# A change to a kernel

A Trainium2 kernel in Tile for eight cores. Each change is traced through the code before it is run; then its result is given, and at the end why.

## The inputs

From the reference program:

~~~python
kernel_name = 'mk_sandwich_d1_jaxref_r4_ddfb4d'
~~~

The reference program's inputs, by name, type and shape, before any split over the cores:

~~~text
L0_attn_hidden_states: bfloat16 [16, 512, 256]
L0_attn_ln_gamma: bfloat16 [256]
L0_attn_ln_beta: bfloat16 [256]
L0_attn_W_qkv: bfloat16 [768, 256]
L0_attn_b_qkv: bfloat16 [768]
L0_attn_W_out: bfloat16 [256, 256]
L0_attn_b_out: bfloat16 [256]
L0_ffn_router_kernel_DE: bfloat16 [256, 8]
L0_ffn_kernel_gating_EDF: bfloat16 [8, 256, 512]
L0_ffn_kernel_up_EDF: bfloat16 [8, 256, 512]
L0_ffn_kernel_down_EFD: bfloat16 [8, 512, 256]
~~~

## The kernel

This version passes the check below.

~~~python
from contextlib import ExitStack
import concourse.bass as bass
from concourse import mybir
from concourse.masks import make_identity
F = mybir.ActivationFunctionType
A = mybir.AluOpType
BF = mybir.dt.bfloat16
F32 = mybir.dt.float32
I32 = mybir.dt.int32
X = mybir.AxisListType.X
ET = mybir.EngineType
PSUM = bass.MemoryType.PSUM
EPS = 1e-5
SAFE = 310.0
def input_shard_spec():
    return {"L0_attn_hidden_states": (("core_a", "core_b", "hbm"), None, None)}
def rsqrt(nc, pool, v, n, name):
    sh = pool.tile([128, n], I32, name=name + "_sh")
    y = pool.tile([128, n], F32, name=name + "_y")
    t = pool.tile([128, n], F32, name=name + "_t")
    nc.vector.tensor_single_scalar(sh[:], v.bitcast(I32), 1, A.arith_shift_right)
    nc.vector.tensor_scalar(y[:].bitcast(I32), sh[:], -1.0, float(0x5F3759DF), A.mult, A.add)
    for _ in range(2):
        nc.vector.tensor_tensor(t[:], y[:], y[:], A.mult)
        nc.vector.scalar_tensor_tensor(t[:], t[:], -0.5, v, A.mult, A.mult)
        nc.vector.scalar_tensor_tensor(y[:], t[:], 1.5, y[:], A.add, A.mult)
    return y
def weave(streams):
    left = [[iter(s), n, 0] for s, n in streams]
    while left:
        one = min(left, key=lambda z: (z[2] + 1) / z[1])
        try:
            next(one[0])
            one[2] += 1
        except StopIteration:
            left.remove(one)
def kernel(tc, ins, outs):
    nc = tc.nc
    x_in = ins["L0_attn_hidden_states"]
    out = outs[0]
    with ExitStack() as es:
        cst = es.enter_context(tc.tile_pool(name="cst", bufs=1))
        wk = es.enter_context(tc.tile_pool(name="wk", bufs=2))
        pp = es.enter_context(tc.tile_pool(name="pp", bufs=1, space=PSUM))
        def ps(tag, bufs, shape, dt=F32):
            return pp.tile(shape, dt, tag=tag, bufs=bufs, name=tag)
        def rot(shape, dt=F32):
            n = 1
            for k in shape[1:]:
                n *= k
            w = 1024 if dt == F32 else 2048
            whole = ps("s", 3, [128, w], dt)
            t = whole[:, 0:n]
            if len(shape) == 3:
                t = t.rearrange("p (a b) -> p a b", a=shape[1])
            elif len(shape) == 4:
                t = t.rearrange("p (a b c) -> p a b c", a=shape[1], b=shape[2])
            return t
        sbig = rot
        ctp = lambda shape, dt=F32: ps("ct", 1, shape, dt)
        yp = lambda shape, dt=F32: ps("y", 1, shape, dt)
        x = cst.tile([128, 8, 256], BF, name="x")
        xf = x_in.rearrange("b s h -> (b s) h").rearrange("(t p) h -> p t h", p=128)
        wq = cst.tile([128, 6, 256], BF, name="wq")
        wqv = ins["L0_attn_W_qkv"].rearrange("(t p) h -> p t h", p=128)
        nc.sync.dma_start(out=x[:, 0:4, :], in_=xf[:, 0:4, :])
        nc.scalar.dma_start(out=wq[:], in_=wqv)
        nc.sync.dma_start(out=x[:, 4:8, :], in_=xf[:, 4:8, :])
        idb = cst.tile([128, 128], BF, name="idb")
        make_identity(nc, idb[:])
        io = cst.tile([128, 1], I32, name="io")
        nc.gpsimd.iota(io[:], pattern=[[0, 1]], base=0, channel_multiplier=1)
        idf = cst.tile([128, 128], F32, name="idf")
        make_identity(nc, idf[:])
        ones = cst.tile([1, 128], BF, name="ones")
        nc.gpsimd.memset(ones[:], 1.0)
        gb = cst.tile([128, 2, 2], BF, name="gb")
        bqp = cst.tile([128, 8], BF, name="bqp")
        bv = cst.tile([128, 2], BF, name="bv")
        rt = cst.tile([128, 2, 8], BF, name="rt")
        bo = cst.tile([1, 256], BF, name="bo")
        nc.vector.memset(bqp[:], 0.0)
        bqv = ins["L0_attn_b_qkv"]
        with nc.allow_non_contiguous_dma(reason="small vectors"):
            nc.scalar.dma_start(out=gb[:, 0, :], in_=ins["L0_attn_ln_gamma"].rearrange("(c p) -> p c", p=128))
            nc.scalar.dma_start(out=gb[:, 1, :], in_=ins["L0_attn_ln_beta"].rearrange("(c p) -> p c", p=128))
            for g in range(4):
                nc.sync.dma_start(
                    out=bqp[32 * g : 32 * g + 16, :],
                    in_=bqv[0:512].rearrange("(t g d) -> g d t", g=4, d=16)[g],
                )
            nc.gpsimd.dma_start(out=bv[:], in_=bqv[512:768].rearrange("(c p) -> p c", p=128))
            nc.gpsimd.dma_start(out=rt[:], in_=ins["L0_ffn_router_kernel_DE"].rearrange("(c p) e -> p c e", p=128))
        nc.gpsimd.dma_start(out=bo[:], in_=ins["L0_attn_b_out"][None, :])
        wo = cst.tile([128, 2, 256], BF, name="wo")
        nc.sync.dma_start(out=wo[:], in_=ins["L0_attn_W_out"].rearrange("(t p) h -> p t h", p=128))
        wg = cst.tile([128, 8, 2, 512], BF, name="wg")
        wu = cst.tile([128, 8, 2, 512], BF, name="wu")
        wd = cst.tile([128, 8, 4, 256], BF, name="wd")
        for e in range(8):
            nc.sync.dma_start(out=wg[:, e], in_=ins["L0_ffn_kernel_gating_EDF"][e].rearrange("(c p) f -> p c f", p=128))
            nc.sync.dma_start(out=wu[:, e], in_=ins["L0_ffn_kernel_up_EDF"][e].rearrange("(c p) f -> p c f", p=128))
            nc.sync.dma_start(out=wd[:, e], in_=ins["L0_ffn_kernel_down_EFD"][e].rearrange("(c p) f -> p c f", p=128))
        io2 = cst.tile([128, 1], I32, name="io2")
        nc.vector.tensor_single_scalar(io2[:], io[:], 31, A.bitwise_and)
        bko = cst.tile([128, 1], F32, name="bko")
        nc.vector.tensor_scalar(bko[:], io2[:], 16.0, None, A.is_equal)
        grp = cst.tile([128, 1], I32, name="grp")
        nc.vector.tensor_single_scalar(grp[:], io[:], 5, A.arith_shift_right)
        low = cst.tile([128, 1], F32, name="low")
        nc.vector.tensor_scalar(low[:], io2[:], 16.0, None, A.is_lt)
        sel = cst.tile([128, 32], BF, name="sel")
        nc.vector.memset(sel[:], 0.0)
        for g in range(4):
            nc.vector.tensor_scalar(sel[:, g : g + 1], grp[:], float(g), low[:, 0:1], A.is_equal, A.mult)
        gbf = cst.tile([128, 2, 2], F32, name="gbf")
        nc.gpsimd.tensor_copy(gbf[:], gb[:])
        bqf = cst.tile([128, 8], F32, name="bqf")
        nc.gpsimd.tensor_copy(bqf[:], bqp[:])
        rtf = cst.tile([128, 2, 8], F32, name="rtf")
        nc.gpsimd.tensor_copy(rtf[:], rt[:])
        nc.gpsimd.tensor_scalar(bqf[:, 4:8], bqf[:, 4:8], bko[:, 0:1], None, A.add)
        wT = cst.tile([128, 2, 8, 4, 32], BF, name="wT")
        nc.vector.memset(wT[:, :, :, :, 16:32], 0.0)
        wvT = cst.tile([128, 2, 256], BF, name="wvT")
        woT = cst.tile([128, 2, 256], BF, name="woT")
        QT = cst.tile([128, 4, 1024], BF, name="QT")
        KT = cst.tile([128, 4, 1024], BF, name="KT")
        va = cst.tile([128, 8, 16, 32], BF, name="va")
        nc.gpsimd.memset(va[:, :, :, 17:32], 0.0)
        nc.gpsimd.memset(va[:, :, :, 16:17], 1.0)
        for c in range(2):
            p = sbig([128, 6, 128], BF)
            for o in range(6):
                nc.tensor.transpose(p[:, o, :], wq[:, o, 128 * c : 128 * c + 128], idb[:])
            nc.scalar.activation(
                wT[:, c, :, :, 0:16],
                p[:, 0:4, :].rearrange("p o (t g s) -> p (o t) g s", g=4, s=16),
                F.Copy,
            )
            nc.scalar.activation(wvT[:, c, :].rearrange("p (o s) -> p o s", o=2), p[:, 4:6, :], F.Copy)
        st = cst.tile([128, 8, 6], F32, name="st")
        mv = cst.tile([128, 8, 2], F32, name="mv")
        xn = cst.tile([128, 8, 256], BF, name="xn")
        xa = cst.tile([128, 8, 256], F32, name="xa")
        xnT = cst.tile([128, 2, 1024], BF, name="xnT")
        btot = cst.tile([128, 256], F32, name="btot")
        flags = cst.tile([1, 2], I32, name="flags")
        def ln1(b):
            t0 = 4 * b
            for t in range(t0, t0 + 4):
                nc.vector.bn_stats(st[:, t, :], x[:, t, :])
                nc.vector.bn_aggr(mv[:, t, :], st[:, t, :])
            ve = cst.tile([128, 4], F32, name=f"ve{b}")
            nc.vector.tensor_scalar(ve[:], mv[:, t0 : t0 + 4, 1], 1.0 + EPS, EPS * EPS, A.mult, A.add)
            r12 = rsqrt(nc, cst, ve[:], 4, f"r12{b}")
            for i in range(4):
                t = t0 + i
                nc.vector.tensor_scalar(xn[:, t, :], x[:, t, :], mv[:, t, 0:1], r12[:, i : i + 1], A.subtract, A.mult)
        def xa_of(b):
            v1 = cst.tile([128, 4], F32, name=f"v1{b}")
            nc.vector.tensor_scalar_add(v1[:], mv[:, 4 * b : 4 * b + 4, 1], EPS)
            r1 = rsqrt(nc, cst, v1[:], 4, f"r1{b}")
            for i in range(4):
                t = 4 * b + i
                nc.gpsimd.tensor_scalar(xa[:, t, :], x[:, t, :], mv[:, t, 0:1], r1[:, i : i + 1], A.subtract, A.mult)
                nc.gpsimd.tensor_tensor(xa[:, t, :], xa[:, t, :], btot[:], A.add)
        def qkv(b):
            sl = slice(512 * b, 512 * b + 512)
            for c in range(2):
                p = rot([128, 512], BF)
                for t in range(4):
                    nc.tensor.transpose(p[:, 128 * t : 128 * t + 128], xn[:, 4 * b + t, 128 * c : 128 * c + 128], idb[:])
                nc.scalar.activation(
                    xnT[:, c, sl], p[:], F.Identity, bias=gbf[:, 1, c : c + 1], scale=gbf[:, 0, c : c + 1]
                )
            yield
            nqk = ctp([128, 512]), yp([128, 512])
            for t in range(4):
                for k in range(2):
                    p = rot([128, 512])
                    for c in range(2):
                        nc.tensor.matmul(
                            p[:], wT[:, c, 4 * k + t].rearrange("p g s -> p (g s)"), xnT[:, c, sl], start=(c == 0), stop=(c == 1)
                        )
                    sq = wk.tile([128, 512], BF, name="sq")
                    bias = bqf[:, 4 * k + t : 4 * k + t + 1]
                    if k == 0:
                        nc.scalar.activation(QT[:, t, sl], p[:], F.Identity, bias=bias)
                        nc.vector.tensor_tensor(sq[:], QT[:, t, sl], QT[:, t, sl], A.mult)
                    else:
                        nc.vector.tensor_scalar_add(KT[:, t, sl], p[:], bias)
                        nc.scalar.activation(sq[:], p[:], F.Square, bias=bias)
                    nc.tensor.matmul(nqk[k][32 * t : 32 * t + 32, :], sel[:], sq[:], start=True, stop=True, tile_position=(0, 32 * t))
                    yield
            mm = wk.tile([128, 2], F32, name="mm")
            for k in range(2):
                nc.vector.tensor_reduce(mm[:, k : k + 1], nqk[k][:], X, A.max)
            nc.vector.tensor_tensor(mm[:, 0:1], mm[:, 0:1], mm[:, 1:2], A.mult)
            pm = rot([128, 128])
            nc.tensor.transpose(pm[0:1, :], mm[:, 0:1], idf[:])
            m1 = wk.tile([1, 1], F32, name="m1")
            nc.vector.tensor_reduce(m1[:], pm[0:1, :], X, A.max)
            nc.vector.tensor_scalar(flags[:, b : b + 1], m1[:], SAFE * SAFE, None, A.is_gt)
            yield
            for kp in range(2):
                p = rot([128, 2, 256])
                for j in range(2):
                    kt = 2 * kp + j
                    for c in range(2):
                        nc.tensor.matmul(
                            p[:, j, :], xnT[:, c, 512 * b + 128 * kt : 512 * b + 128 * kt + 128], wvT[:, c, :],
                            start=(c == 0), stop=(c == 1), skip_group_check=True,
                        )
                nc.scalar.activation(
                    va[:, 4 * b + 2 * kp : 4 * b + 2 * kp + 2, :, 0:16], p[:].rearrange("p j (h d) -> p j h d", d=16), F.Copy
                )
                yield
        def guard(b):
            sl = slice(512 * b, 512 * b + 512)
            unsafe = nc.values_load(flags[0:1, b : b + 1], engines=[ET.PE, ET.DVE], min_val=0, max_val=1)
            with tc.If(unsafe > 0):
                for qt in range(4):
                    q0 = 512 * b + 128 * qt
                    for t in range(4):
                        nm = wk.tile([128, 128], BF, name="nm")
                        nc.vector.memset(nm[:], 0.0)
                        for g in range(4):
                            p = rot([128, 512])
                            nc.tensor.matmul(
                                p[:], QT[32 * g : 32 * g + 16, t, q0 : q0 + 128], KT[32 * g : 32 * g + 16, t, sl], start=True, stop=True
                            )
                            nc.vector.tensor_reduce(nm[:, 32 * g + 16 : 32 * g + 17], p[:], X, A.max, negate=True)
                        pt = rot([128, 128], BF)
                        nc.tensor.transpose(pt[:], nm[:], idb[:])
                        nc.vector.tensor_tensor(QT[:, t, q0 : q0 + 128], QT[:, t, q0 : q0 + 128], pt[:], A.add)
        x1 = xa
        res = cst.tile([128, 8, 256], BF, name="res")
        st8 = {}
        def attn(i):
            b, q0 = i // 2, 256 * i
            cts = wk.tile([128, 4, 256], BF, name="cts")
            pend = []
            def av():
                ct, t, kp, pts = pend.pop(0)
                for j in range(2):
                    for g in range(4):
                        nc.tensor.matmul(
                            ct[32 * g : 32 * g + 32, t % 2, :],
                            va[:, 4 * b + 2 * kp + j, 4 * t + g, :],
                            pts[g // 2][:, g % 2, j, :],
                            start=(kp == 0 and j == 0 and t % 2 == 0),
                            stop=(kp == 1 and j == 1),
                            skip_group_check=True,
                            tile_position=(0, 32 * g),
                        )
                if t % 2 == 1 and kp == 1:
                    nc.scalar.activation(cts[:, t - 1 : t + 1, :], ct[:], F.Copy)
            ct = None
            for t in range(4):
                for kp in range(2):
                    pts = []
                    for gp in range(2):
                        s = sbig([128, 2, 2, 256])
                        for j in range(2):
                            k0 = 512 * b + 128 * (2 * kp + j)
                            for gg in range(2):
                                g = 2 * gp + gg
                                nc.tensor.matmul(
                                    s[:, gg, j, :], KT[32 * g : 32 * g + 32, t, k0 : k0 + 128],
                                    QT[32 * g : 32 * g + 32, t, q0 : q0 + 256], start=True, stop=True,
                                )
                        pt = wk.tile([128, 2, 2, 256], BF, name="pt", bufs=6)
                        nc.scalar.activation(pt[:], s[:], F.Exp, scale=0.25)
                        pts.append(pt)
                        if gp == 0 and pend:
                            av()
                        yield
                    if t % 2 == 0 and kp == 0:
                        ct = ctp([128, 2, 256])
                    pend.append((ct, t, kp, pts))
            av()
            st8[i] = cts
        def post(i):
            cts = st8.pop(i)
            ctx = wk.tile([128, 2, 16, 16], BF, name="ctx")
            p = rot([128, 2, 16, 32], BF)
            for q in range(2):
                for t in range(4):
                    nc.tensor.transpose(
                        p[:, q, 4 * t : 4 * t + 4, :].rearrange("p h d -> p (h d)"), cts[:, t, 128 * q : 128 * q + 128], idb[:]
                    )
            rc = wk.tile([128, 2, 16], F32, name="rc")
            nc.vector.reciprocal(rc[:], p[:, :, :, 16])
            nc.vector.tensor_tensor(ctx[:], p[:, :, :, 0:16], rc[:].unsqueeze(3).to_broadcast([128, 2, 16, 16]), A.mult)
            yield
            p = rot([128, 2, 2, 128], BF)
            for c in range(2):
                for q in range(2):
                    nc.tensor.transpose(p[:, c, q, :], ctx[:, q, 8 * c : 8 * c + 8, :].rearrange("p h d -> p (h d)"), idb[:])
            cT = wk.tile([128, 2, 2, 128], BF, name="cT")
            nc.vector.tensor_copy(cT[:], p[:])
            yield
            po = rot([128, 2, 256])
            for q in range(2):
                for c in range(2):
                    nc.tensor.matmul(po[:, q, :], cT[:, c, q, :], woT[:, c, :], start=(c == 0), stop=(c == 1), skip_group_check=True)
            tt_ = wk.tile([128, 2, 256], F32, name="tt_")
            nc.vector.tensor_tensor(tt_[:], po[:], xa[:, 2 * i : 2 * i + 2, :], A.add)
            yield
            def stats(src, nm):
                m = wk.tile([128, 2, 2], F32, name=nm + "m")
                s6 = wk.tile([128, 2, 6], F32, name=nm + "s")
                for q in range(2):
                    nc.vector.bn_stats(s6[:, q, :], src[:, q, :])
                    nc.vector.bn_aggr(m[:, q, :], s6[:, q, :])
                v = wk.tile([128, 2], F32, name=nm + "v")
                nc.vector.tensor_scalar_add(v[:], m[:, :, 1], EPS)
                return m, rsqrt(nc, wk, v[:], 2, nm + "r")
            st8["stats"] = stats
            m, r = stats(tt_, "la")
            for q in range(2):
                nc.vector.tensor_scalar(tt_[:, q, :], tt_[:, q, :], m[:, q, 0:1], r[:, q : q + 1], A.subtract, A.mult)
            x1b = x1[:, 2 * i : 2 * i + 2, :]
            nc.vector.tensor_tensor(x1b, tt_[:], x[:, 2 * i : 2 * i + 2, :], A.add)
            yield
            m, r = stats(x1b, "lb")
            xf2 = wk.tile([128, 2, 256], F32, name="xf2", bufs=1)
            for q in range(2):
                nc.vector.tensor_scalar(xf2[:, q, :], x1[:, 2 * i + q, :], m[:, q, 0:1], r[:, q : q + 1], A.subtract, A.mult)
            yield
            p = rot([128, 2, 256])
            for q in range(2):
                for c in range(2):
                    nc.tensor.transpose(p[:, c, 128 * q : 128 * q + 128], xf2[:, q, 128 * c : 128 * c + 128], idf[:])
            xTf = wk.tile([128, 2, 256], F32, name="xTf", bufs=1)
            nc.vector.tensor_copy(xTf[:], p[:])
            xT = wk.tile([128, 2, 256], BF, name="xT", bufs=4)
            nc.scalar.activation(xT[:], p[:], F.Copy)
            yield
            pl = rot([128, 2, 8])
            for q in range(2):
                for c in range(2):
                    nc.tensor.matmul(
                        pl[:, q, :], xTf[:, c, 128 * q : 128 * q + 128], rtf[:, c, :], start=(c == 0), stop=(c == 1), skip_group_check=True
                    )
            lg = wk.tile([128, 2, 8], F32, name="lg")
            nc.vector.tensor_copy(lg[:], pl[:])
            m8 = wk.tile([128, 2, 8], F32, name="m8")
            for q in range(2):
                nc.vector.max(m8[:, q, :], lg[:, q, :])
            yield
            ngl = wk.tile([128, 2, 8], F32, name="ngl")
            nc.vector.tensor_tensor(ngl[:], lg[:], m8[:, :, 0:1].to_broadcast([128, 2, 8]), A.subtract)
            ex = wk.tile([128, 2, 8], F32, name="ex")
            nc.scalar.activation(ex[:], ngl[:], F.Exp)
            dd = wk.tile([128, 2, 2], F32, name="dd")
            nc.vector.tensor_tensor(dd[:, :, 0], m8[:, :, 1], m8[:, :, 0], A.subtract)
            e2 = wk.tile([128, 2], F32, name="e2")
            nc.scalar.activation(e2[:], dd[:, :, 0], F.Exp)
            sm = wk.tile([128, 2], F32, name="sm")
            nc.vector.tensor_reduce(sm[:], ex[:], X, A.add)
            rs = wk.tile([128, 2], F32, name="rs")
            nc.vector.reciprocal(rs[:], sm[:])
            nc.vector.scalar_tensor_tensor(dd[:, :, 1], e2[:], 1.0, rs[:], A.subtract, A.mult)
            ed = wk.tile([128, 2], F32, name="ed")
            nc.scalar.activation(ed[:], dd[:, :, 1], F.Exp)
            yield
            w1 = wk.tile([128, 2, 1], F32, name="w1")
            nc.vector.tensor_scalar(w1[:, :, 0], ed[:], 1.0, 2.0, A.add, A.mult)
            nc.vector.reciprocal(w1[:], w1[:])
            w2 = wk.tile([128, 2, 1], F32, name="w2")
            nc.vector.tensor_scalar(w2[:], w1[:], -1.0, 0.5, A.mult, A.add)
            o1 = wk.tile([128, 2, 8], F32, name="o1")
            o2 = wk.tile([128, 2, 8], F32, name="o2")
            wts = wk.tile([128, 2, 8], BF, name="wts", bufs=4)
            bc = lambda a: a.to_broadcast([128, 2, 8])
            nc.vector.tensor_tensor(o1[:], lg[:], bc(m8[:, :, 0:1]), A.is_equal)
            nc.vector.tensor_tensor(o2[:], lg[:], bc(m8[:, :, 1:2]), A.is_equal)
            nc.vector.tensor_tensor(o1[:], o1[:], bc(w1[:]), A.mult)
            nc.vector.tensor_tensor(o2[:], o2[:], bc(w2[:]), A.mult)
            nc.vector.tensor_tensor(wts[:], o1[:], o2[:], A.add)
            yield
            st8[("f", i)] = (xT, wts)
        def ffn(i):
            xT, wts = st8.pop(("f", i))
            y = yp([128, 2, 256])
            xw = {}
            def weigh(e2):
                p = rot([128, 2, 256])
                for ee in range(2):
                    e = 2 * e2 + ee
                    for q in range(2):
                        nc.tensor.matmul(
                            p[:, ee, 128 * q : 128 * q + 128], wts[:, q, e : e + 1].to_broadcast([128, 128]), idb[:], start=True, stop=True
                        )
                wbc = wk.tile([128, 2, 256], BF, name="wbc")
                nc.scalar.activation(wbc[:], p[:], F.Copy)
                for ee in range(2):
                    xw[2 * e2 + ee] = w = wk.tile([128, 2, 256], BF, name="xw", bufs=4)
                    nc.gpsimd.tensor_tensor(w[:], xT[:], wbc[:, ee : ee + 1, :].to_broadcast([128, 2, 256]), A.mult)
            weigh(0)
            for e in range(8):
                if e % 2 == 0 and e < 6:
                    weigh(e // 2 + 1)
                hh = wk.tile([128, 4, 256], BF, name="hh")
                for fp in range(2):
                    pgu = rot([128, 2, 2, 256])
                    pg, pu = pgu[:, 0], pgu[:, 1]
                    for w, src, p in ((wg, xT[:], pg), (wu, xw[e], pu)):
                        for ff in range(2):
                            f = 2 * fp + ff
                            for c in range(2):
                                nc.tensor.matmul(
                                    p[:, ff, :], w[:, e, c, 128 * f : 128 * f + 128], src[:, c, :],
                                    start=(c == 0), stop=(c == 1), skip_group_check=True,
                                )
                    th = wk.tile([128, 2, 256], BF, name="th")
                    nc.scalar.activation(th[:], pg[:], F.Tanh, scale=0.5)
                    a_ = wk.tile([128, 2, 256], BF, name="a_")
                    nc.vector.scalar_tensor_tensor(a_[:], th[:], 1.0, pg[:], A.add, A.mult)
                    nc.vector.tensor_tensor(hh[:, 2 * fp : 2 * fp + 2, :], a_[:], pu[:], A.mult)
                    yield
                for q in range(2):
                    for f in range(4):
                        nc.tensor.matmul(
                            y[:, q, :], hh[:, f, 128 * q : 128 * q + 128], wd[:, e, f, :],
                            start=(e == 0 and q == 0 and f == 0), stop=(e == 7 and f == 3), skip_group_check=True,
                        )
                yield
            m, r = st8["stats"](y, "lc")
            t_ = wk.tile([128, 2, 256], F32, name="yn", bufs=1)
            for q in range(2):
                nc.vector.tensor_scalar(t_[:, q, :], y[:, q, :], m[:, q, 0:1], r[:, q : q + 1], A.subtract, A.mult)
                nc.vector.tensor_tensor(res[:, 2 * i + q, :], t_[:, q, :], x1[:, 2 * i + q, :], A.add)
            yield
        def run(g):
            for _ in g:
                pass
        ln1(0)
        run(qkv(0))
        for c in range(2):
            p = rot([128, 2, 128], BF)
            for o in range(2):
                nc.tensor.transpose(p[:, o, :], wo[:, o, 128 * c : 128 * c + 128], idb[:])
            nc.vector.tensor_copy(woT[:, c, :].rearrange("p (o s) -> p o s", o=2), p[:])
        guard(0)
        def misc():
            ln1(1)
            yield
            pb = rot([128, 256])
            for c in range(2):
                nc.tensor.matmul(pb[0:1, :], bv[:, c : c + 1], woT[:, c, :], start=(c == 0), stop=False)
            nc.tensor.matmul(pb[0:1, :], ones[0:1, 0:1], bo[:], start=False, stop=True)
            bt = cst.tile([1, 256], F32, name="bt")
            nc.vector.tensor_copy(bt[:], pb[0:1, :])
            bhi = cst.tile([1, 256], BF, name="bhi")
            nc.vector.tensor_copy(bhi[:], bt[:])
            blo = cst.tile([1, 256], BF, name="blo")
            nc.vector.tensor_tensor(blo[:], bt[:], bhi[:], A.subtract)
            pb2 = rot([128, 256])
            nc.tensor.matmul(pb2[:], ones[:], bhi[:], start=True, stop=False)
            nc.tensor.matmul(pb2[:], ones[:], blo[:], start=False, stop=True)
            nc.vector.tensor_copy(btot[:], pb2[:])
            xa_of(0)
            yield
            yield from qkv(1)
            xa_of(1)
        every = [cst.tile([128, 8, 512], BF, name=f"every{i}") for i in range(4)]
        of = out.rearrange("b s h -> (b s) h").rearrange("(r i t p) h -> i p r t h", p=128, t=2, i=4)
        def chain(*gs):
            for g in gs:
                yield from g
        with tc.collective(replica_groups=[list(range(8))], shared_outs=[t[:] for t in every], sems=4) as cc:
            incs = []
            def send(i):
                incs.append(
                    cc.remote_dma_broadcast_einops(
                        every[i][:], res[:, 2 * i : 2 * i + 2, :].rearrange("p t h -> p (t h)"),
                        remote_sem=cc.sems[i], repeat="R p f -> S p R f",
                    )
                )
            def recv(i):
                cc.wait_inc(cc.sems[i], incs[i], acquire=[every[i][:]])
                for t in range(2):
                    nc.sync.dma_start(
                        out=of[i, :, :, t, :], in_=every[i][:].rearrange("p r (t h) -> p r t h", h=256)[:, :, t, :]
                    )
            weave([(attn(0), 16), (misc(), 14)])
            guard(1)
            weave([(attn(1), 16), (post(0), 9)])
            weave([(attn(2), 16), (post(1), 9)])
            weave([(attn(3), 16), (post(2), 9)])
            run(post(3))
            run(ffn(0))
            send(0)
            run(ffn(1))
            send(1)
            recv(0)
            run(ffn(2))
            send(2)
            recv(1)
            run(ffn(3))
            send(3)
            recv(2)
            recv(3)
~~~

## The check

Each version is built for the chip and then run in the instruction-level simulator with its race detector on. The run must end, and the outputs must be finite and agree with the reference within bounds. A version can fail by a data race, a semaphore race, a deadlock, NaN or inf, wrong values, a read of memory that it has not written, or a refusal by the build. The simulator fills memory that was never written with NaN and refuses most reads of bytes that still belong to an earlier tile. Tile gives a tile its slot at its first write; tiles of one tag take their slots in the order in which the code first writes them, while other ready work may be reordered; a deadlock over slots is found when the kernel is built.

## Change 1, to the kernel above

~~~diff
--- before.py
+++ after.py
@@ -124,7 +124,8 @@
         nc.vector.memset(wT[:, :, :, :, 16:32], 0.0)
         wvT = cst.tile([128, 2, 256], BF, name="wvT")
         woT = cst.tile([128, 2, 256], BF, name="woT")
-        QT = cst.tile([128, 4, 1024], BF, name="QT")
+        QM = cst.tile([128, 2, 4, 4, 512], BF, name="QM")
+        nc.gpsimd.memset(QM[:, 0], 0.0)
         KT = cst.tile([128, 4, 1024], BF, name="KT")
         va = cst.tile([128, 8, 16, 32], BF, name="va")
         nc.gpsimd.memset(va[:, :, :, 17:32], 0.0)
@@ -186,8 +187,13 @@
                     sq = wk.tile([128, 512], BF, name="sq")
                     bias = bqf[:, 4 * k + t : 4 * k + t + 1]
                     if k == 0:
-                        nc.scalar.activation(QT[:, t, sl], p[:], F.Identity, bias=bias)
-                        nc.vector.tensor_tensor(sq[:], QT[:, t, sl], QT[:, t, sl], A.mult)
+                        qt = wk.tile([128, 512], BF, name="qt")
+                        nc.scalar.activation(qt[:], p[:], F.Identity, bias=bias)
+                        for g in range(4):
+                            r = slice(32 * g, 32 * g + 32)
+                            eng = nc.vector if g < 3 else nc.gpsimd
+                            eng.tensor_copy(QM[r, b, t, g, :], qt[r, :])
+                        nc.vector.tensor_tensor(sq[:], qt[:], qt[:], A.mult)
                     else:
                         nc.vector.tensor_scalar_add(KT[:, t, sl], p[:], bias)
                         nc.scalar.activation(sq[:], p[:], F.Square, bias=bias)
@@ -221,65 +227,63 @@
             unsafe = nc.values_load(flags[0:1, b : b + 1], engines=[ET.PE, ET.DVE], min_val=0, max_val=1)
             with tc.If(unsafe > 0):
                 for qt in range(4):
-                    q0 = 512 * b + 128 * qt
                     for t in range(4):
                         nm = wk.tile([128, 128], BF, name="nm")
                         nc.vector.memset(nm[:], 0.0)
                         for g in range(4):
                             p = rot([128, 512])
                             nc.tensor.matmul(
-                                p[:], QT[32 * g : 32 * g + 16, t, q0 : q0 + 128], KT[32 * g : 32 * g + 16, t, sl], start=True, stop=True
+                                p[:], QM[:, b, t, g, 128 * qt : 128 * qt + 128], KT[:, t, sl], start=True, stop=True
                             )
                             nc.vector.tensor_reduce(nm[:, 32 * g + 16 : 32 * g + 17], p[:], X, A.max, negate=True)
                         pt = rot([128, 128], BF)
                         nc.tensor.transpose(pt[:], nm[:], idb[:])
-                        nc.vector.tensor_tensor(QT[:, t, q0 : q0 + 128], QT[:, t, q0 : q0 + 128], pt[:], A.add)
+                        for g in range(4):
+                            r = slice(32 * g, 32 * g + 32)
+                            qm = QM[r, b, t, g, 128 * qt : 128 * qt + 128]
+                            nc.vector.tensor_tensor(qm, qm, pt[r, :], A.add)
         x1 = xa
         res = cst.tile([128, 8, 256], BF, name="res")
+        nc.gpsimd.memset(QM[:, 1], 0.0)
         st8 = {}
         def attn(i):
-            b, q0 = i // 2, 256 * i
+            b, q0 = i // 2, 256 * (i % 2)
             cts = wk.tile([128, 4, 256], BF, name="cts")
             pend = []
-            def av():
-                ct, t, kp, pts = pend.pop(0)
-                for j in range(2):
+            ct = None
+            def av(t):
+                for kc in range(4):
                     for g in range(4):
                         nc.tensor.matmul(
                             ct[32 * g : 32 * g + 32, t % 2, :],
-                            va[:, 4 * b + 2 * kp + j, 4 * t + g, :],
-                            pts[g // 2][:, g % 2, j, :],
-                            start=(kp == 0 and j == 0 and t % 2 == 0),
-                            stop=(kp == 1 and j == 1),
+                            va[:, 4 * b + kc, 4 * t + g, :],
+                            pend[kc][:, g, :],
+                            start=(kc == 0 and t % 2 == 0),
+                            stop=(kc == 3),
                             skip_group_check=True,
                             tile_position=(0, 32 * g),
                         )
-                if t % 2 == 1 and kp == 1:
-                    nc.scalar.activation(cts[:, t - 1 : t + 1, :], ct[:], F.Copy)
-            ct = None
+                del pend[:4]
+                if t % 2 == 1:
+                    nc.vector.tensor_copy(cts[:, t - 1 : t + 1, :], ct[:])
             for t in range(4):
-                for kp in range(2):
-                    pts = []
-                    for gp in range(2):
-                        s = sbig([128, 2, 2, 256])
-                        for j in range(2):
-                            k0 = 512 * b + 128 * (2 * kp + j)
-                            for gg in range(2):
-                                g = 2 * gp + gg
-                                nc.tensor.matmul(
-                                    s[:, gg, j, :], KT[32 * g : 32 * g + 32, t, k0 : k0 + 128],
-                                    QT[32 * g : 32 * g + 32, t, q0 : q0 + 256], start=True, stop=True,
-                                )
-                        pt = wk.tile([128, 2, 2, 256], BF, name="pt", bufs=6)
-                        nc.scalar.activation(pt[:], s[:], F.Exp, scale=0.25)
-                        pts.append(pt)
-                        if gp == 0 and pend:
-                            av()
-                        yield
-                    if t % 2 == 0 and kp == 0:
-                        ct = ctp([128, 2, 256])
-                    pend.append((ct, t, kp, pts))
-            av()
+                for kc in range(4):
+                    s = sbig([128, 4, 256])
+                    k0 = 512 * b + 128 * kc
+                    for h in range(2):
+                        nc.tensor.matmul(
+                            s[:, 2 * h : 2 * h + 2, :], KT[:, t, k0 : k0 + 128], QM[:, b, t, 2 * h : 2 * h + 2, q0 : q0 + 256],
+                            start=True, stop=True,
+                        )
+                    pt = wk.tile([128, 4, 256], BF, name="pt", bufs=7)
+                    nc.scalar.activation(pt[:], s[:], F.Exp, scale=0.25)
+                    pend.append(pt)
+                    if kc == 1 and t > 0:
+                        if t % 2 == 1:
+                            ct = ctp([128, 2, 256])
+                        av(t - 1)
+                    yield
+            av(3)
             st8[i] = cts
         def post(i):
             cts = st8.pop(i)
@@ -466,25 +470,25 @@
             yield
             yield from qkv(1)
             xa_of(1)
-        every = [cst.tile([128, 8, 512], BF, name=f"every{i}") for i in range(4)]
-        of = out.rearrange("b s h -> (b s) h").rearrange("(r i t p) h -> i p r t h", p=128, t=2, i=4)
+        every = [nc.dram_tensor(f"every{i}", [1024, 512], BF).ap() for i in range(4)]
+        of = out.rearrange("b s h -> (b s) h").rearrange("(r i t p) h -> i r p t h", p=128, t=2, i=4)
         def chain(*gs):
             for g in gs:
                 yield from g
-        with tc.collective(replica_groups=[list(range(8))], shared_outs=[t[:] for t in every], sems=4) as cc:
+        with tc.collective(replica_groups=[list(range(8))], shared_outs=every, sems=4) as cc:
             incs = []
             def send(i):
                 incs.append(
                     cc.remote_dma_broadcast_einops(
-                        every[i][:], res[:, 2 * i : 2 * i + 2, :].rearrange("p t h -> p (t h)"),
-                        remote_sem=cc.sems[i], repeat="R p f -> S p R f",
+                        every[i], res[:, 2 * i : 2 * i + 2, :].rearrange("p t h -> p (t h)"),
+                        remote_sem=cc.sems[i], repeat="R p f -> S (R p) f",
                     )
                 )
             def recv(i):
-                cc.wait_inc(cc.sems[i], incs[i], acquire=[every[i][:]])
+                cc.wait_inc(cc.sems[i], incs[i], acquire=[every[i]])
                 for t in range(2):
                     nc.sync.dma_start(
-                        out=of[i, :, :, t, :], in_=every[i][:].rearrange("p r (t h) -> p r t h", h=256)[:, :, t, :]
+                        out=of[i, :, :, t, :], in_=every[i].rearrange("(r p) (t h) -> r p t h", r=8, t=2)[:, :, t, :]
                     )
             weave([(attn(0), 16), (misc(), 14)])
             guard(1)
~~~

### Trace

**1. The hunks in order.**
- `QT` becomes `QM` [128,2,4,4,512] BF; the Pool engine memsets half 0.
- `qkv`: new `wk` tag `qt` (2 bufs). Scalar writes it; Vector (g 0–2) and Pool (g 3) copy 32-row bands into `QM`.
- `guard`: matmul over all 128 rows of `QM` and `KT`; four banded adds.
- A Pool memset of `QM[:, 1]`.
- `attn`: score tile [128,4,256] in tag `s`; `pt` gets 7 bufs; `ct` is made at `kc == 1` of odd t; `av(t)` handles a whole t; the `ct` copy moves to Vector.
- `every` moves from SBUF to DRAM; the einops pattern and output view change.

**2. Space.** `QM` takes 2·4·4·512·2 = 32768 B where `QT` took 8192, so +24576. `every` returned 4·8·512·2 = 32768. `pt` adds 2048 and `qt` adds 2·1024. The net is −4096 B, so SBUF use falls.

**3. Is the masked score product the same?** Group g of `QM` is nonzero only in rows 32g..32g+31, from `QM[r, b, t, g, :]`. The other rows are the memset zeros. The K rows are finite everywhere: 0–15 data, row 16 equal to 1 through `bko`, 17–31 zero through the `wT` memset. Contraction over 128 rows therefore gives group g alone. Each h writes 2·256 fp32 = 2 KiB, one bank, within the limit the Trainium skill gives for a matmul output on its PSUM page. `q0 = 256 * (i % 2)` indexes the 512 columns of half b. Values agree.

**4. Guard.** Row 16 of Q is 0 before the add, so the 128-row product equals the 16-row one. The add `nc.vector.tensor_tensor(qm, qm, pt[r, :], A.add)` has one PSUM input and one SBUF input. Legal.

**5. Unwritten bytes in `QM`?** `nc.gpsimd.memset(QM[:, 0], 0.0)` precedes every band copy of half 0. `QM[:, 1]` is zeroed in code order before `ln1(0)`, hence before `qkv(1)`. Tile orders the overlapping writes. Pool touches SBUF only here.

**6. Accumulation flags in `ct`.** `start=(kc == 0 and t % 2 == 0)` clears each quadrant's bank once. For odd t the bits of its columns are clear, so kc 0 overwrites and later kc add. All four kc of even t come before odd t starts. Sums hold. `del pend[:4]` drops exactly the four just used: at `kc == 1`, t > 0, the list holds 6 and keeps 2.

**7. Slots during `weave([(attn(0), 16), (misc(), 14)])`.** Tag `ct` has one slot, and both `attn` and `qkv(1)` use it: `nqk = ctp([128, 512]), yp([128, 512])`. Which is first in code? Misc step 1 is `ln1(1)`, step 2 runs through `xa_of(0)`, step 3 is the transposes of `qkv(1)`. Steps 4–11 are the (t,k) pairs. `weave` compares j/16 with m/14:
- attn1 .0625, misc1 .071, attn2 .125, misc2 .143, attn3 .188, misc3 .214, attn4 .25;
- misc4 .286: the first `nqk[0]` matmul;
- attn5 .313, misc5 .357, attn6 .375: t=1, kc=1, which creates `ct` and calls `av(0)`.

So `nqk[0]` is now first and attn's `ct` second. Previously the first `av()` ran in attn3, before misc4.

**8. When does `nqk[0]` give up the slot?** Its reader is `nc.vector.tensor_reduce(mm[:, k : k + 1], nqk[k][:], X, A.max)` at misc12, after the writes of t=3, k=0 at misc10 (.714). Until then `av(0)` cannot write `ct`.

**9. Can attention advance meanwhile?** `av(0)` is the only reader of pt #1–#4, so these stay held. `pt` has 7 slots: attn1–attn7 take #1–#7. attn8 (t=1, kc=3, .5) writes its score tile in `s`, but its `Exp` needs pt #8, which waits for #1, hence for `av(0)`. That score tile keeps its `s` slot. attn9 (.5625) does the same. Two of the 3 `s` slots are stuck.

**10. Does the third slot let `qkv(1)` finish?** The order is attn9 .5625, misc8 .571, attn10 .625, misc9 .643. misc8 is t=2, k=0; its `p` is read into `qt` and released, since `sq` drains into `nqk`, which holds its slot. Then attn10 (t=2, kc=0's successor, kc=1) takes the slot for its score tile, whose `Exp` needs pt #10. All three `s` slots are now held by attn8, attn9 and attn10.

misc9 (t=2, k=1) needs an `s` tile for `p = rot([128, 512])`. None is free.

**11. Is this a closed cycle?** misc9's `p` waits for a score tile; that tile waits for `Exp` into pt #8; pt #8 waits for `av(0)` to read #1; `av(0)` waits for the `ct` slot; the slot waits for the reduction of `nqk[0]`; that needs misc10's product, behind misc9's `p`. Could the scheduler put misc9's `p` ahead of attn8's tile? No: tiles of one tag are first written in code order, and attn8–attn10 precede misc9. Reordering other ready work frees nothing.

**12. Did the passing version have the same cycle?** There attn's first `ct` was written at attn3 and released by the `av()` in attn9. misc4–misc7 lie before that: sq #1 and #2 fill two slots, sq #3 waits, and misc7's `p` holds one `s` slot. Two remained for scores, so it drained. The contrast agrees with its passing.

**13. DRAM `every`.** The broadcast puts [128,512] per rank into `S (R p) f` = 1024 rows; `recv` views `(r p) (t h)`, matching `of` as `i r p t h`. `wait_inc` still carries `acquire=[every[i]]`. Whether `cc` accepts DRAM destinations is not in the printed lines; no fault is visible.

**14. Weighing.** Arithmetic, masks, space and operands close. The slot cycle of steps 7–11 follows from code order and buffer counts on every schedule, and it is found when the kernel is built. The forecast is a deadlock over tags `ct`, `pt` and `s` in the first weave.

Verdict before the run: it deadlocks (chance of passing: 6 in 100).

### Result

The version deadlocked.

~~~text
concourse.bass_interp.DeadlockException: Deadlock detected!
Tile ct_827 (needed by I-828, InstMatmult from kernel.py::257) is waiting for a slot of tag 'ct' (without tag= or offset=, a tile's tag is its name) of pool 'pp' (bufs=1); all of that tag's slots are held by ct_796.
Tile pt_864 (needed by I-865, InstActivation from kernel.py::279) is waiting for a slot of tag 'pt' (without tag= or offset=, a tile's tag is its name) of pool 'wk' (bufs=7); all of that tag's slots are held by pt_707, pt_737, pt_777, pt_794, pt_813, pt_825, pt_859.
Tile s_912 (needed by I-913, InstMatmult from kernel.py::184) is waiting for a slot of tag 's' (without tag= or offset=, a tile's tag is its name) of pool 'pp' (bufs=3); all of that tag's slots are held by s_861, s_873, s_890.
If the tiles on a line above must be live at the same time, raise bufs= for their tag or give some of them another tag.
Core 0, ins I-829, InstMatmult from kernel.py::257 deadlocked waiting for instruction I-828, InstMatmult from kernel.py::257 to start in instruction I-829
Core 0, ins I-830, InstMatmult from kernel.py::257 deadlocked waiting for instruction I-828, InstMatmult from kernel.py::257 to start in instruction I-830
Core 0, ins I-832, InstMatmult from kernel.py::257 deadlocked waiting for instruction I-830, InstMatmult from kernels/tile_own_8
~~~

## Trying a fix

Steps 7 to 11 found it: ct_827 waits on ct_796 (`nqk[0]`), pt_864 on seven `pt` tiles, s_912 on s_861, s_873 and s_890. PSUM's 8 banks are taken, so the repair must place misc10's projection before attn8's score tile, the first whose `Exp` lacks a slot.

~~~diff
--- before.py
+++ after.py
@@ -491,5 +491,5 @@
                         out=of[i, :, :, t, :], in_=every[i].rearrange("(r p) (t h) -> r p t h", r=8, t=2)[:, :, t, :]
                     )
-            weave([(attn(0), 16), (misc(), 14)])
+            weave([(attn(0), 11), (misc(), 14)])
             guard(1)
             weave([(attn(1), 16), (post(0), 9)])
~~~

With 11, misc10 falls at .714 and attn8 at .727. The seven earlier exponentials fit in `pt`, so every write of `nqk[0]` can finish; its reduction needs no `s` slot and frees `ct` for `av(0)`. The second attention `ct`, at attn14, follows misc12. Space is unchanged. The remaining risk lies in what the deadlock hid: the DRAM destinations of the broadcast and the banded Pool copies into `QM`. Chance of passing: 77 in 100.

The patched version passed the check.

The pass confirms that the new ratio removes the cycle, and shows no second fault in the simulator; the patched version was not run on a chip. "must place misc10's projection before attn8's score tile" is too strong: two score tiles may wait in `s`, so before attn10 suffices. It cures the fault by the code order alone: the tags and buffer counts stay as they are, and attn12 to attn16 now come after misc14 in the code. Taking `nqk[0]` off tag `ct` would also break this cycle, but with all 8 banks taken it would have to share another tag.

## Why change 1 failed

The deciding rule is the stated Tile rule that tiles of one tag take their slots in the code order of their first writes. Two interleaved streams may therefore share a single-slot tag only if the first holder can finish with what the waiting stream leaves free.

In the passing kernel `av()` first ran in step 3 (.188), before misc4, so attention had `ct` first. The build stops while the instructions are being ordered, so no program exists and nothing reaches a chip.

The trace in hindsight. Steps 7 to 11 decided it, and the message confirms them.

Step 12 is false in "sq #1 and #2 fill two slots, sq #3 waits". sq #2 is the k=1 tile and drains into `nqk[1]` under tag `y`, which is free. sq #1 and #3, both k=0, fill the slots, and sq #4 in misc7 waits. Its conclusion that one projection tile holds an `s` slot stands.

The pass settles, for the simulator, step 13's doubt about DRAM destinations: the patched version leaves `every` as the change made it.

To carry over. When a change delays the first write of a tile whose single-slot tag another interleaved stream also uses, recompute which stream writes first. Then check whether that holder can finish with the slots the blocked stream keeps, here of `pt` and `s`.
